# A change to a kernel

A Trainium2 kernel in raw Bass. Each change is traced through the code before it is run; then its result is given, and at the end why.

## The inputs

From the reference program:

~~~python
kernel_name = 'mk_adj_ffn_d1_adj_r2_1599d5'
~~~

The reference program's inputs, by name, type and shape:

~~~text
x: float32 [8, 1024, 128]
adj: float32 [8, 1024, 1024]
L0_gnn_epsilon: float32 []
L0_gnn_W1: float32 [128, 512]
L0_gnn_b1: float32 [512]
L0_gnn_rms_weight: float32 [512]
L0_gnn_W2: float32 [512, 128]
L0_gnn_b2: float32 [128]
L0_ffn_Wg: float32 [8, 128]
L0_ffn_bg: float32 [8]
L0_ffn_W1: float32 [8, 512, 128]
L0_ffn_b1: float32 [8, 512]
L0_ffn_W2: float32 [8, 128, 512]
L0_ffn_b2: float32 [8, 128]
~~~

## The kernel

This version passes the check below. Parts that the changes do not touch are left out, as marked.

~~~python
from contextlib import ExitStack
import numpy as np
import concourse.bass as bass
from concourse import mybir
FP32 = mybir.dt.float32
FP32R = mybir.dt.float32r
BF16 = mybir.dt.bfloat16
I32 = mybir.dt.int32
ALU = mybir.AluOpType
ACT = mybir.ActivationFunctionType
AX = mybir.AxisListType
P = 128
TILE = 256
def build(nc, x, adj, eps, W1, b1, rms_w, W2, b2, Wg, bg, F1, fb1, F2, fb2, out):
    B, N, D = x.shape
    H = W1.shape[1]
    E = Wg.shape[0]
    TOK = B * N
    NT = TOK // P
    TPB = N // P
    GT = 4
    GTOK = GT * P
    NG = NT // GT
    GPB = TPB // GT
    assert GPB == 2
    HC = H // P
    J = TILE // P
    NTILE = (2 * TOK + E * (TILE - 1)) // TILE
    MAXT = -(-TOK // TILE)
    R = TOK + TILE
    SPARE = NTILE - -(-2 * TOK // TILE)
    ID, GAP, CHOICE = D, D + 1, D + 2
    ROW = D + 3
    CB1, CB2 = 0, HC
    BROW = CB2 + D
    BIG = 3.0e38
    slots = nc.dram_tensor("slots", [E * R + SPARE * TILE, ROW], FP32, kind="Internal").ap()
    ctx = ExitStack()
    with ctx:
        def sb(name, shape, dt=FP32):
            return ctx.enter_context(nc.sbuf_tensor(name, shape, dt))
        def sem(name):
            return ctx.enter_context(nc.semaphore(name))
# ... lines 44 to 48 left out
        xn_hi = sb("xn_hi", [P, TPB, D], FP32R)
        xn_lo = sb("xn_lo", [P, TPB, D], FP32R)
        aggT_hi = sb("aggT_hi", [P, GTOK], FP32R)
        aggT_lo = sb("aggT_lo", [P, GTOK], FP32R)
        hb = sb("hb", [P, GT, H])
        hn = sb("hn", [P, GT, H])
        siluT = sb("siluT", [P, HC, GTOK])
        rows = [sb(f"rows{i}", [P, 2, GT, ROW]) for i in range(2)]
        xn2T = sb("xn2T", [P, GTOK])
        W1e_hi = sb("W1e_hi", [P, E, H], FP32R)
        W1e_lo = sb("W1e_lo", [P, E, H], FP32R)
        W1cur = [sb(f"W1cur{i}", [P, 2, H], FP32R) for i in range(2)]
        W2e = sb("W2e", [P, E, H])
        biases = sb("biases", [P, E, BROW])
        W1_hi = sb("W1_hi", [P, H], FP32R)
        W1_lo = sb("W1_lo", [P, H], FP32R)
        W2s = sb("W2s", [P, HC, D])
        b1s = sb("b1s", [P, H])
        b2s = sb("b2s", [P, D])
        bgs = sb("bgs", [P, E])
        epss = sb("epss", [P, 1])
        NS = HC + E * HC + E
# ... lines 71 to 102 left out
        both = sb("both", [P, GT + 1, E], BF16)
        base = sb("base", [P, E])
        base0 = sb("base0", [P, E])
        place = sb("place", [P, GT, E])
        picked = sb("picked", [P, 2, GT, E])
        dest = [sb(f"dest{i}", [P, 2, GT], I32) for i in range(2)]
        step_k = sb("step_k", [1, E, MAXT])
        t_cnt = sb("t_cnt", [1, E])
        t_gt = sb("t_gt", [1, E, MAXT])
        t_nt = sb("t_nt", [1, E])
        upto = sb("upto", [1, E, E])
        t_m = sb("t_m", [1, E, E])
        t_end = sb("t_end", [1, E])
        t_idx = sb("t_idx", [1, NTILE, E])
        t_ge = sb("t_ge", [1, NTILE, E])
        t_gn = sb("t_gn", [1, NTILE, E])
        t_e = sb("t_e", [1, NTILE])
        t_s = sb("t_s", [1, NTILE])
        t_o = sb("t_o", [1, NTILE])
        table = sb("table", [1, 2, NTILE], I32)
        tail = sb("tail", [1, E], I32)
        share = [sb(f"share{i}", [P, J]) for i in range(4)]
        share_e = [sb(f"share_e{i}", [P, J]) for i in range(4)]
        share_n = [sb(f"share_n{i}", [P, J]) for i in range(4)]
        share_d = [sb(f"share_d{i}", [P, J]) for i in range(4)]
        goes = [sb(f"goes{i}", [P, J], I32) for i in range(4)]
        F1raw = adj_in[0][:, :, :].rearrange("p a n -> p (a n)").rearrange("p (c d) -> p c d", d=D)
        F2raw = adj_in[1][:, :, :].rearrange("p a n -> p (a n)").rearrange("p (e h) -> p e h", h=H)
        hT = [a[:, :, :].rearrange("p t h -> p (t h)")[:, 0:HC * TILE].rearrange("p (c t) -> p c t", c=HC)
              for a in (hb, hn)]
        xeT_hi = [a[:, 0:TILE] for a in adjT_hi]
        xeT_lo = [a[:, 0:TILE] for a in adjT_lo]
        W1_raw = hb[:, 0, :]
        flat = [a[:, :, :].rearrange("p a n -> p (a n)") for a in adj_in]
        at = iter(range(0, flat[0].shape[1], J * D))
# ... lines 138 to 142 left out
        def bank(name):
            return ctx.enter_context(nc.psum_tensor(name, [P, 512], FP32))
        ps_t = [bank(f"ps_t{i}") for i in range(2)]
# ... lines 146 to 200 left out
        s_dve = sem("dve_order")
        s_act = sem("act_order")
        s_pool = sem("pool_order")
        s_turn = sem("pool_turns")
        s_dve2 = sem("dve_share_order")
        s_turn_dve = sem("dve_turns")
        s_spare = sem("spare_rows_filled")
        s_tails = sem("tails_filled")
        s_table = sem("table_ready")
        s_wT = sem("weights_transposed")
        s_wTa = sem("weights_copied_act")
        s_wTd = sem("weights_copied_dve")
        s_fb1c = sem("fb1_copied")
        s_slot = [sem(f"slot_in{i}") for i in range(4)]
        s_W1cur = [sem(f"W1cur_in{i}") for i in range(2)]
        s_bias = [sem(f"biases_in{i}") for i in range(4)]
        s_eT = sem("tile_transposed")
        s_eTh = sem("xeT_hi_ready")
        s_eTc = sem("xeT_lo_ready")
# ... lines 220 to 224 left out
        s_ye = sem("ye_ready")
        s_ysc = [sem(f"results_scattered{i}") for i in range(4)]
        s_exp = sem("share_exp_ready")
        s_share = sem("share_ready")
# ... lines 229 to 233 left out
        def wait(eng, s, v):
            if not (isinstance(v, int) and v <= 0):
                eng.wait_ge(s, v)
        class Order:
            def __init__(self, eng, s, links):
                self.eng, self.s, self.links, self.base, self.k = eng, s, links, 0, 0
            def step(self, base):
                self.base, self.k = base, 0
            def link(self, ins):
                self.k += 1
                ins.then_inc(self.s, 1)
                self.eng.wait_ge(self.s, self.base + self.k)
            def end(self):
                assert self.k <= self.links, self.k
                if self.k < self.links:
                    self.eng.sem_inc(self.s, self.links - self.k)
        def first_part(eng, step, last):
            def peeled(g):
                step(g, g % 2, g // 2)
            for g in range(4):
                peeled(g)
            with eng.Fori(2, B - 1) as b:
                for par in range(2):
                    step(b * 2 + par, par, b)
            for g in range(NG - 2, last + 1):
                peeled(g)
        def has(g, lag):
            return not isinstance(g, int) or 0 <= g - lag < NG
        LOOPED = (NTILE - 4) // 4
        def second_part(eng, step, lag):
            for t in range(4):
                step(t, t)
            with eng.Fori(1, 1 + LOOPED) as i:
                for k in range(4):
                    step(i * 4 + k, k)
            for t in range(4 + 4 * LOOPED, NTILE + lag):
                step(t, t % 4)
        def live(t, lag):
            return not isinstance(t, int) or 0 <= t - lag < NTILE
        def turn(t, k, n):
            return (t - k % n) // n if isinstance(t, int) else None
        block = ctx.enter_context(nc.Block())
        def fill_tails(eng, experts):
            for e in experts:
                row = eng.value_load(tail[0:1, e:e + 1], min_val=e * R, max_val=e * R + TOK)
                eng.dma_start(slots[bass.ds(row, TILE), :].rearrange("(p j) c -> p j c", j=J),
                              pad_rows[:, :, :]).then_inc(s_tails, 16)
        @block.sync
        def _(sp):
            sp.dma_start(epss[:, :], eps.to_broadcast([P, 1])).then_inc(s_eps, 16)
# ... lines 284 to 289 left out
            def load_group(b):
                for par in range(2):
                    g = b * 2 + par
                    sp.wait_ge(s_tp, b * (2 * TPB) + (par - 1) * TPB)
                    src = adj_g[g] if isinstance(g, int) else adj_g[bass.ds(g, 1)].rearrange("o p t m -> (o p) t m")
                    sp.dma_start(adj_in[par][:, :, :], src).then_inc(s_adj[par], 16)
                    if has(g, 4):
                        store_x1(g - 4)
            def store_x1(q):
                sp.wait_ge(s_x1, q + 1)
                a, z = q * GT, (q + 1) * GT
                dst, src = ((out_t[:, a:z, :], x_all[:, a:z, :]) if isinstance(q, int) else
                            (out_t[:, bass.ds(a, GT), :], x_all[:, bass.ds(a, GT), :]))
                sp.dma_start(dst, src).then_inc(s_stored, 16)
            load_group(1)
            with sp.Fori(2, B) as b:
# ... lines 306 to 317 left out
            sp.wait_ge(s_scat[1], 16 * GT * NG)
            sp.wait_ge(s_wTa, 2 * E)
            sp.wait_ge(s_wTd, E)
            sp.wait_ge(s_fb1c, 1)
            sp.wait_ge(s_fb2, 16)
            def load(t, k):
                expert = sp.value_load(table[0:1, 0, bass.ds(t, 1)], min_val=0, max_val=E - 1)
                first = sp.value_load(table[0:1, 1, bass.ds(t, 1)], min_val=0,
                                      max_val=E * R + (SPARE - 1) * TILE)
                wait(sp, s_eT, t - 3)
                wait(sp, s_goes, t - 3)
                wait(sp, s_share, t - 3)
                sp.dma_start(slot[k][:, :, :], slots[bass.ds(first, TILE), :]
                             .rearrange("(p j) c -> p j c", j=J)).then_inc(s_slot[k], 16)
                wait(sp, s_l1, 4 * (t - 1))
                for half, w in enumerate((W1e_hi, W1e_lo)):
                    sp.dma_start(W1cur[k % 2][:, half, :].bitcast(FP32),
                                 w[:, bass.ds(expert, 1), :].rearrange("p o w -> p (o w)").bitcast(FP32)
                                 ).then_inc(s_W1cur[k % 2], 16)
                wait(sp, s_reluA, 2 * (t - 3))
                wait(sp, s_reluD, 2 * (t - 3))
                wait(sp, s_yb, t - 3)
                sp.dma_start(bcur[k],
                             biases[:, bass.ds(expert, 1), :].rearrange("p o w -> p (o w)")
                             ).then_inc(s_bias[k], 16)
            second_part(sp, load, 0)
        @block.tensor
        def _(pe):
            pe.wait_ge(s_ident, 1)
            def expert_weights(e):
# ... lines 348 to 352 left out
                for c in range(HC):
                    ins = pe.transpose(ps_t[0][:, c * P:(c + 1) * P], F1raw[:, e * HC + c, :], ident[:, :])
                ins.then_inc(s_wT, 1)
                wait(pe, s_wTa, 2 * e)
                for c in range(HC):
                    ins = pe.transpose(ps_t[1][:, c * P:(c + 1) * P], F2raw[:, e, c * P:(c + 1) * P], ident[:, :])
                ins.then_inc(s_wT, 1)
            def three_passes(out_, w_hi, w_lo, m_hi, m_lo, start, stop):
                pe.matmul(out_, w_hi, m_hi, start=start, stop=False)
                pe.matmul(out_, w_hi, m_lo, start=False, stop=False)
                return pe.matmul(out_, w_lo, m_hi, start=False, stop=stop)
            def transpose_rows(buf, m):
                for j in range(GT):
                    ins = pe.transpose(ps_t[m % 2][:, j * P:(j + 1) * P],
                                       adj_in[buf][:, j, m * P:(m + 1) * P], ident[:, :])
                ins.then_inc(s_tp, 1)
# ... lines 369 to 371 left out
            def step(g, par, b):
                def M(m):
# ... lines 374 to 387 left out
                    elif isinstance(g, int) and g == NG and m % 2 == 0:
                        expert_weights(m // 2)
                def first_layer(tiles):
                    q = g - 1
                    for j in tiles:
                        if j < 2:
                            wait(pe, s_silu, 4 * q - 1 + j)
                        else:
                            pe.wait_ge(s_hb, 4 * q + j - 1)
                        js = slice(j * P, (j + 1) * P)
                        three_passes(ps_h[j % 2][:, :], aggT_hi[:, js], aggT_lo[:, js], W1_hi[:, :], W1_lo[:, :],
                                     start=True, stop=True).then_inc(s_h, 1)
                def transpose_hidden(chunks):
                    q = g - 1
                    for c in chunks:
                        if c >= 2:
                            pe.wait_ge(s_silu, 4 * q + c - 1)
                        for j in range(GT):
                            ins = pe.transpose(ps_h[c % 2][:, j * P:(j + 1) * P],
                                               hn[:, j, c * P:(c + 1) * P], ident[:, :])
                        ins.then_inc(s_hT, 1)
# ... lines 409 to 479 left out
            def expert_of(t):
                return pe.value_load(table[0:1, 0, bass.ds(t, 1)], min_val=0, max_val=E - 1)
            def of(w, expert):
                return w[:, bass.ds(expert, 1), :].rearrange("p o w -> p (o w)")
            pe.wait_ge(s_table, 1)
            pe.wait_ge(s_wTa, 2 * E)
            pe.wait_ge(s_wTd, E)
            def tile(t, k):
                if live(t, 0):
                    pe.wait_ge(s_slot[k], 16 * (t // 4 + 1) if isinstance(t, int) else t * 4 + (16 - 4 * k))
                    wait(pe, s_eTc, t - 1)
                    for j in range(J):
                        ins = pe.transpose(ps_e[k % 2][:, j * P:(j + 1) * P], slot[k][:, j, 0:D], ident[:, :])
                    ins.then_inc(s_eT, 1)
                if live(t, 1):
                    u, ku = t - 1, (k - 1) % 4
                    pe.wait_ge(s_eTc, u + 1)
                    pe.wait_ge(s_bias[ku],
                               16 * (u // 4 + 1) if isinstance(u, int) else u * 4 + (16 - 4 * ku))
                    pe.wait_ge(s_W1cur[ku % 2],
                               32 * (u // 2 + 1) if isinstance(u, int) else u * 16 + (32 - 16 * (ku % 2)))
                    for c in range(HC):
                        wait(pe, s_reluD if c % 2 else s_reluA, 2 * (u - 1) + c // 2 + 1)
                        cs = slice(c * P, (c + 1) * P)
                        three_passes(ps_1[c][:, 0:TILE], W1cur[ku % 2][:, 0, cs], W1cur[ku % 2][:, 1, cs],
                                     xeT_hi[ku % 2], xeT_lo[ku % 2], start=True, stop=True).then_inc(s_l1, 1)
                if live(t, 2):
                    u, ku = t - 2, (k - 2) % 4
                    pe.wait_ge(s_reluA, 2 * u + 2)
                    pe.wait_ge(s_reluD, 2 * u + 2)
                    wait(pe, s_yb, u - 1)
                    expert = expert_of(u)
                    for j in range(J):
                        for c in range(HC):
                            ins = pe.matmul(ps_2[ku % 2][:, j * P:(j + 1) * P], hT[ku % 2][:, c, j * P:(j + 1) * P],
                                            of(W2e, expert)[:, c * D:(c + 1) * D],
                                            start=(c == 0), stop=(c == HC - 1))
                    ins.then_inc(s_l2, 1)
            second_part(pe, tile, 2)
        @block.scalar
        def _(act):
# ... lines 521 to 523 left out
            act.dma_start(small[HC + E * HC:NS, :], Wg[:, :]).then_inc(s_const, 16)
            act.dma_start(W1_raw, W1[:, :]).then_inc(s_const, 16)
            act.dma_start(b1s[:, :], b1[None, :].to_broadcast([P, H])).then_inc(s_const, 16)
            act.dma_start(b2s[:, :], b2[None, :].to_broadcast([P, D])).then_inc(s_const, 16)
            act.dma_start(bgs[:, :], bg[None, :].to_broadcast([P, E])).then_inc(s_const, 16)
            act.dma_start(W2s[:, 0:2, :], W2[0:H // 2, :].rearrange("(c p) d -> p c d", p=P)).then_inc(s_const, 16)
            act.dma_start(W2s[:, 2:4, :], W2[H // 2:H, :].rearrange("(c p) d -> p c d", p=P)).then_inc(s_const, 16)
            act.dma_start(biases[:, :, CB2:CB2 + D], fb2[None, :, :].to_broadcast([P, E, D])).then_inc(s_fb2, 16)
            def copy_weights(e):
                for i, dst in enumerate((W1e_hi, W2e)):
                    act.wait_ge(s_wT, 2 * e + i + 1)
                    act.activation(dst[:, e, :], ps_t[i][:, :], ACT.Copy).then_inc(s_wTa, 1)
            def normalise(b, half):
                if half == 0:
                    act.wait_ge(s_rs1, b + 1)
                    wait(act, s_xl, b * 2)
                for j in range(half * GT, (half + 1) * GT):
                    t = b * TPB + j
                    src = x_all[:, t, :] if isinstance(t, int) else x_all[:, bass.ds(t, 1), :].rearrange("p o d -> p (o d)")
                    ins = act.activation(xn[:, j, :], src, ACT.Identity, bias=shift1[:, j:j + 1], scale=rstd1[:, j:j + 1])
                ins.then_inc(s_xn, 1)
            def high_half(b, i):
                act.wait_ge(s_xn, b * 2 + i + 1)
                h = slice(i * (TPB // 2), (i + 1) * (TPB // 2))
                act.activation(xn_hi[:, h, :], xn[:, h, :], ACT.Copy).then_inc(s_xh, 1)
            def high_part(n, m):
                act.wait_ge(s_tp, n + 1)
                act.activation(adjT_hi[m % 2][:, :], ps_t[m % 2][:, :], ACT.Copy).then_inc(s_hi, 1)
            for i in range(2):
                normalise(0, i)
# ... lines 554 to 556 left out
            def step(g, par, b):
                def evac(m):
                    if has(g, 0 if m < TPB else -1):
                        high_part(TPB * g + m, m)
                    elif isinstance(g, int) and g == NG and m % 2 == 0:
                        copy_weights(m // 2 - 1)
                def square(j):
                    if has(g, 1):
                        if j == 0:
                            wait(act, s_rms, g - 1)
                            wait(act, s_hT, 4 * (g - 1))
                        act.wait_ge(s_hb, 4 * (g - 1) + j + 1)
                        act.activation(hn[:, j, :], hb[:, j, :], ACT.Square,
                                       accum_out=ss[:, j:j + 1]).then_inc(s_ss, 1)
                def silu(c):
                    if has(g, 1):
                        if c == 0:
                            wait(act, s_y, g - 1)
                        act.wait_ge(s_hT, 4 * (g - 1) + c + 1)
                        act.activation(siluT[:, c, :], ps_h[c % 2][:, :], ACT.Silu,
                                       scale=rmsT[:, c:c + 1]).then_inc(s_silu, 1)
# ... lines 578 to 590 left out
                if has(g, 2):
                    q = g - 2
                    act.wait_ge(s_xT, q + 1)
                    wait(act, s_gate, q)
                    act.activation(xn2T[:, :], ps_y[:, :], ACT.Copy).then_inc(s_xTc, 1)
                if isinstance(g, int) and g == 0:
                    act.wait_ge(s_const, 16 * 9)
                    act.activation(W1_hi[:, :], W1_raw, ACT.Copy).then_inc(s_W1h, 1)
                if isinstance(g, int) and g == 1:
                    act.wait_ge(s_smallc, 1)
                    act.activation(biases[:, :, CB1:CB1 + HC], fb1T.rearrange("p (e c) -> p e c", c=HC),
                                   ACT.Copy).then_inc(s_fb1c, 1)
                if has(g, 1):
                    act.wait_ge(s_rms, g)
# ... lines 605 to 620 left out
                if has(g, 0):
                    act.wait_ge(s_mm, TPB * g + TPB)
                    act.activation(aggT_hi[:, :], ps_agg[par][:, :], ACT.Copy).then_inc(s_aggh, 1)
                if has(g, 2):
                    q = g - 2
                    act.wait_ge(s_row1, q + 1)
                    act.activation(rows[par][:, 1, :, 0:D], rows[par][:, 0, :, 0:D], ACT.Copy).then_inc(s_row2, 1)
                if isinstance(g, int) and g == NG + 1:
                    copy_weights(6)
# ... lines 630 to 635 left out
            def tile(t, k):
                if live(t, 0):
                    act.wait_ge(s_eT, t + 1)
                    wait(act, s_l1, 4 * (t - 1))
                    act.activation(xeT_hi[k % 2], ps_e[k % 2][:, 0:TILE], ACT.Copy).then_inc(s_eTh, 1)
                    act.wait_ge(s_slot[k], 16 * (t // 4 + 1) if isinstance(t, int) else t * 4 + (16 - 4 * k))
                    wait(act, s_share, t - 3)
                    act.activation(share_e[k][:, :], slot[k][:, :, GAP], ACT.Exp).then_inc(s_exp, 1)
                if live(t, 1):
                    u, ku = t - 1, (k - 1) % 4
                    for c in (0, 2):
                        act.wait_ge(s_l1, 4 * u + c + 1)
                        wait(act, s_l2, u - 1)
                        act.activation(hT[ku % 2][:, c, :], ps_1[c][:, 0:TILE], ACT.Relu,
                                       bias=bcur[ku][:, CB1 + c:CB1 + c + 1]).then_inc(s_reluA, 1)
                if live(t, 2):
                    u, ku = t - 2, (k - 2) % 4
                    act.wait_ge(s_share, u + 1)
                    act.wait_ge(s_yb, u + 1)
                    wait(act, s_ysc[ku], (u // 4) * 16 * J if isinstance(u, int) else (u - ku) * (4 * J))
                    for j in range(J):
                        ins = act.activation(ye[ku][:, j, :], yb[ku % 2][:, j, :], ACT.Copy, scale=share[ku][:, j:j + 1])
                    ins.then_inc(s_ye, 1)
            second_part(act, tile, 2)
        @block.gpsimd
        def _(pool):
            order = Order(pool, s_pool, 6)
            order.step(0)
            pool.memset(ident[:, :], 0.0)
# ... lines 665 to 670 left out
            order.link(pool.memset(ones[:, :], 1.0))
            pool.affine_select(out=ident[:, :], in_=ident[:, :], compare_op=ALU.not_equal, fill=1.0, base=0,
                               pattern=[[-1, P]], channel_multiplier=1).then_inc(s_ident, 1)
            pool.affine_select(out=earlier[:, :], in_=earlier[:, :], compare_op=ALU.is_gt, fill=0.0, base=0,
                               pattern=[[1, P]], channel_multiplier=-1)
            pool.iota(token_id[:, :], [[P, NT]], base=0, channel_multiplier=1,
                      allow_small_or_imprecise_dtypes=True)
            for i in range(2):
                for c in range(2):
                    pool.memset(rows[i][:, c, :, CHOICE:CHOICE + 1], float(c))
            pool.iota(falling[:, :, :], [[0, GT], [-1, E]], base=E, channel_multiplier=0,
                      allow_small_or_imprecise_dtypes=True)
            pool.iota(base0[:, :], [[R, E]], base=0, channel_multiplier=0, allow_small_or_imprecise_dtypes=True)
            pool.iota(step_k[:, :, :], [[0, E], [TILE, MAXT]], base=0, channel_multiplier=0,
                      allow_small_or_imprecise_dtypes=True)
            pool.iota(t_idx[:, :, :], [[1, NTILE], [0, E]], base=0, channel_multiplier=0,
                      allow_small_or_imprecise_dtypes=True)
            pool.iota(upto[:, :, :], [[1, E], [-1, E]], base=0, channel_multiplier=0,
                      allow_small_or_imprecise_dtypes=True)
            order.link(pool.iota(pad_rows[:, :, ID], [[1, J]], base=TOK, channel_multiplier=J,
                                 allow_small_or_imprecise_dtypes=True))
            pool.memset(both_pad := both[:, GT:GT + 1, :], 0.0).then_inc(s_made, 1)
            pool.wait_ge(s_eps, 16)
            order.link(pool.tensor_scalar(eps_ident[:, :], ident[:, :], epss[:, 0:1], 1.0, ALU.mult, ALU.mult))
            def inv_sqrt(square_, eps_, scratch, result, n, s_done):
                order.link(pool.tensor_tensor(scratch, square_, eps_[:, 0:n], ALU.add))
                pool.tensor_tensor(result, scratch, minus_half[:, 0:n], ALU.pow).then_inc(s_done, 1)
            def ln1_factors():
                order.link(pool.tensor_tensor(ve1[:, :], mv1[:, :, 1], ln_eps[:, :], ALU.add))
                order.link(pool.tensor_tensor(rstd1[:, :], ve1[:, :], minus_half[:, :], ALU.pow))
                order.link(pool.tensor_tensor(ve1[:, :], mv1[:, :, 0], rstd1[:, :], ALU.mult))
                pool.tensor_tensor(shift1[:, :], zeros[:, :], ve1[:, :], ALU.subtract).then_inc(s_rs1, 1)
            def add_eps(g, par, b):
                pool.wait_ge(s_adj[par], 16 * b + 16)
                for j in range(GT):
                    col = (par * GT + j) * P
                    pool.tensor_tensor(adj_in[par][:, j, col:col + P], adj_in[par][:, j, col:col + P],
                                       eps_ident[:, :], ALU.add).then_inc(s_epsadd, 1)
            def x_plus_b2(b):
                xv = x_all[:, bass.ds(b * TPB, TPB), :] if not isinstance(b, int) else x_all[:, b * TPB:(b + 1) * TPB, :]
                pool.tensor_tensor(xv, xv, b2s[:, None, :].broadcast_to([P, TPB, D]), ALU.add).then_inc(s_xb, 1)
            pool.wait_ge(s_mv1, 1)
            ln1_factors()
# ... lines 714 to 721 left out
            def scatter_rows(g, par, c):
                for j in range(GT):
                    pool.indirect_dma_start(
                        out=slots, out_offset=bass.IndirectOffsetOnAxis(ap=dest[1 - par][:, c, j:j + 1], axis=0),
                        in_=rows[1 - par][:, c, j, :], in_offset=None,
                        bounds_check=E * R - 1, oob_is_err=True).then_inc(s_scat[1 - par], 16)
            def step(g, par, b):
                order.step((g + 1) * 6)
                if has(g, 3):
                    pool.wait_ge(s_dest, g - 2)
                    pool.wait_ge(s_row2, g - 2)
                if has(g, 2):
                    q = g - 2
                    pool.wait_ge(s_mv2, q + 1)
                    wait(pool, s_row1, q)
                    inv_sqrt(mv2[:, :, 1], ln_eps, ve2[:, :], rstd2[:, :], GT, s_rs2)
                if has(g, 1):
                    q = g - 1
                    pool.wait_ge(s_ss, 4 * q + 4)
                    wait(pool, s_hn, q)
                    wait(pool, s_hna, q)
                    inv_sqrt(ss[:, :], rms_eps, rms_var[:, :], rms_rstd[:, :], GT, s_rms)
                if has(g, -1):
                    add_eps(g + 1, 1 - par, b + par)
                if isinstance(g, int) and g == 0:
                    pool.wait_ge(s_const, 16 * 9)
                if par == 0 and has(g, 0):
                    pool.wait_ge(s_xn, b * 2 + 2)
                    pool.sem_inc(s_turn, 1)
                    x_plus_b2(b)
                if has(g, 3):
                    for c in range(2):
                        if not (isinstance(g, int) and g == NG + 1 and c == 0):
                            scatter_rows(g, par, c)
                if isinstance(g, int) and g == NG:
                    pool.wait_ge(s_dest, g - 1)
                    pool.wait_ge(s_row2, g - 1)
                    scatter_rows(g + 1, 1 - par, 0)
                if par == 0 and has(g, -2):
                    pool.wait_ge(s_mv1, b + 2)
                    ln1_factors()
                order.end()
            first_part(pool, step, NG + 2)
            pool.wait_ge(s_stored, 16 * NG)
            pool.wait_ge(s_spare, 16 * (SPARE + 1))
            def add_results(t, k):
                if live(t, 2):
                    u, ku = t - 2, (k - 2) % 4
                    pool.wait_ge(s_ye, u + 1)
                    pool.wait_ge(s_goes, u + 1)
                    prev = u - 1
                    if not (isinstance(u, int) and u == 0):
                        pool.wait_ge(s_ysc[(ku - 1) % 4],
                                     (prev // 4 + 1) * 16 * J if isinstance(u, int)
                                     else prev * (4 * J) + (4 - (ku - 1) % 4) * (4 * J))
                    pool.sem_inc(s_turn, 1)
                    for j in range(J):
                        pool.indirect_dma_start(
                            out=out, out_offset=bass.IndirectOffsetOnAxis(ap=goes[ku][:, j:j + 1], axis=0),
                            in_=ye[ku][:, j, :], in_offset=None, bounds_check=TOK + TILE - 1,
                            compute_op=ALU.add).then_inc(s_ysc[ku], 16)
            second_part(pool, add_results, 2)
            for k in range(4):
                pool.wait_ge(s_ysc[k], 16 * J * ((NTILE + 3 - k) // 4))
        @block.vector
        def _(dve):
            order = Order(dve, s_dve, 22)
            order.step(0)
            def token_tile(t):
                return x_all[:, t, :] if isinstance(t, int) else x_all[:, bass.ds(t, 1), :].rearrange("p o d -> p (o d)")
            def ln1_stats(b, half):
                for j in range(half * GT, (half + 1) * GT):
                    ins = dve.bn_stats(st1[:, j, :], token_tile(b * TPB + j))
                order.link(ins)
            def ln1_aggregate(b):
                for j in range(TPB):
                    ins = dve.bn_aggr(mv1[:, j, :], st1[:, j, :])
                ins.then_inc(s_mv1, 1)
# ... lines 800 to 803 left out
            dve.wait_ge(s_made, 1)
            dve.tensor_copy(base[:, :], base0[:, :])
            dve.tensor_scalar(upto[:, :, :], upto[:, :, :], 0.0, None, ALU.is_ge)
            def low_half(b, i):
                dve.wait_ge(s_xh, b * 2 + i + 1)
                h = slice(i * (TPB // 2), (i + 1) * (TPB // 2))
                dve.tensor_tensor(xn_lo[:, h, :], xn[:, h, :], xn_hi[:, h, :].bitcast(FP32),
                                  ALU.subtract).then_inc(s_xl, 1)
            def low_part(n, m):
                dve.wait_ge(s_hi, n + 1)
                dve.tensor_tensor(adjT_lo[m % 2][:, :], ps_t[m % 2][:, :], adjT_hi[m % 2][:, :].bitcast(FP32),
                                  ALU.subtract).then_inc(s_lo, 1)
            def low_weights(e):
                dve.wait_ge(s_wTa, 2 * e + 1)
                dve.tensor_tensor(W1e_lo[:, e, :], ps_t[0][:, :], W1e_hi[:, e, :].bitcast(FP32),
                                  ALU.subtract).then_inc(s_wTd, 1)
            low_half(0, 0)
            low_half(0, 1)
            low_part(0, 0)
            low_part(1, 1)
            order.end()
            def step(g, par, b):
                order.step((g + 1) * 22)
                def evac(m):
                    if has(g, 0 if m < TPB else -1):
                        low_part(TPB * g + m, m)
                    elif isinstance(g, int) and g == NG and m % 2 == 0:
                        low_weights(m // 2 - 1)
                def add_b1(tiles):
                    if has(g, 1):
                        for j in tiles:
                            dve.wait_ge(s_h, 4 * (g - 1) + j + 1)
                            dve.tensor_tensor(hb[:, j, :], ps_h[j % 2][:, :], b1s[:, :], ALU.add).then_inc(s_hb, 1)
                def best(c, src):
                    order.link(dve.reduce_max(top[:, c, :], src[:, :, :], AX.X))
                    order.link(dve.tensor_tensor(tied[:, :, :], src[:, :, :],
                                                 top[:, c, :, None].broadcast_to([P, GT, E]), ALU.is_equal))
                    order.link(dve.tensor_tensor(tied[:, :, :], tied[:, :, :], falling[:, :, :], ALU.mult))
                    order.link(dve.reduce_max(first_of[:, c, :], tied[:, :, :], AX.X))
                    order.link(dve.tensor_tensor(onehot[:, c, :, :], falling[:, :, :],
                                                 first_of[:, c, :, None].broadcast_to([P, GT, E]), ALU.is_equal))
# ... lines 845 to 863 left out
                if has(g, 2):
                    q = g - 2
                    wait(dve, s_scat[par], (q // 2) * 128 if isinstance(q, int) else (q - par) * 64)
                    ids = token_id[:, q * GT:(q + 1) * GT] if isinstance(q, int) else token_id[:, bass.ds(q * GT, GT)]
                    dve.tensor_copy(rows[par][:, :, :, ID], ids[:, None, :].broadcast_to([P, 2, GT]))
# ... lines 869 to 880 left out
                if par == 0 and has(g, -2):
                    if isinstance(b, int) and b <= 1:
                        dve.wait_ge(s_xs if b == 0 else s_xr, 16)
                    ln1_stats(b + 1, 0)
                if has(g, 1):
# ... lines 886 to 899 left out
                if has(g, 2):
                    order.link(dve.scalar_tensor_tensor(rest[:, :, :], onehot[:, 0, :, :], -BIG, score[:, :, :],
                                                        ALU.mult, ALU.add))
                    best(1, rest)
                    dve.tensor_tensor(both[:, 0:GT, :], onehot[:, 0, :, :], onehot[:, 1, :, :], ALU.add).then_inc(s_both, 1)
                    order.link(dve.tensor_tensor(rows[par][:, :, :, GAP], top[:, 1, None, :].broadcast_to([P, 2, GT]),
                                                 top[:, 0, None, :].broadcast_to([P, 2, GT]), ALU.subtract))
# ... lines 907 to 918 left out
                if has(g, 2):
                    q = g - 2
                    dve.wait_ge(s_rank, q + 1)
                    order.link(dve.tensor_tensor(place[:, :, :], ps_g[:, 0:GT * E].rearrange("p (t e) -> p t e", e=E),
                                                 base[:, None, :].broadcast_to([P, GT, E]), ALU.add))
                    dve.tensor_tensor(base[:, :], base[:, :], ps_g[:, GT * E:(GT + 1) * E], ALU.add).then_inc(s_base, 1)
                    order.link(dve.tensor_tensor(picked[:, :, :, :], onehot[:, :, :, :],
                                                 place[:, None, :, :].broadcast_to([P, 2, GT, E]), ALU.mult))
                    wait(dve, s_scat[par], (q // 2) * 128 if isinstance(q, int) else (q - par) * 64)
                    with nc.allow_low_precision(reason="sums of whole numbers below 2**24, one of them not zero"):
                        dve.tensor_reduce(dest[par][:, :, :].rearrange("p c t -> p (c t)"),
                                          picked[:, :, :, :].rearrange("p c t e -> p (c t) e"),
                                          AX.X, ALU.add).then_inc(s_dest, 1)
                if par == 0 and has(g, -2):
                    ln1_aggregate(b + 1)
                if has(g, 1):
# ... lines 935 to 937 left out
                    xv = x_all[:, q * GT:(q + 1) * GT, :] if isinstance(q, int) else x_all[:, bass.ds(q * GT, GT), :]
                    dve.tensor_tensor(xv, ps_y[:, :].rearrange("p (t d) -> p t d", d=D), xv, ALU.add).then_inc(s_x1, 1)
                if isinstance(g, int) and g == 0:
                    dve.wait_ge(s_smallT, 1)
# ... lines 942 to 946 left out
            dve.wait_ge(s_base, NG)
            dve.tensor_copy(tail[:, :], base[0:1, :])
            order.link(dve.tensor_tensor(t_cnt[:, :], base[0:1, :], base0[0:1, :], ALU.subtract))
            order.link(dve.tensor_tensor(t_gt[:, :, :], t_cnt[:, :, None].broadcast_to([1, E, MAXT]), step_k[:, :, :], ALU.is_gt))
            order.link(dve.tensor_reduce(t_nt[:, :], t_gt[:, :, :], AX.X, ALU.add))
            order.link(dve.tensor_tensor(t_m[:, :, :], t_nt[:, None, :].broadcast_to([1, E, E]), upto[:, :, :], ALU.mult))
            order.link(dve.tensor_reduce(t_end[:, :], t_m[:, :, :], AX.X, ALU.add))
            order.link(dve.tensor_tensor(t_ge[:, :, :], t_idx[:, :, :], t_end[:, None, :].broadcast_to([1, NTILE, E]), ALU.is_ge))
            order.link(dve.tensor_tensor(t_gn[:, :, :], t_ge[:, :, :], t_nt[:, None, :].broadcast_to([1, NTILE, E]), ALU.mult))
            dve.tensor_reduce(t_e[:, :], t_ge[:, :, :], AX.X, ALU.add)
            order.link(dve.tensor_reduce(t_s[:, :], t_gn[:, :, :], AX.X, ALU.add))
            order.link(dve.tensor_tensor(t_o[:, :], t_idx[:, :, 0], t_s[:, :], ALU.subtract))
            order.link(dve.tensor_scalar(t_o[:, :], t_o[:, :], float(TILE), None, ALU.mult))
            dve.scalar_tensor_tensor(table[:, 1, :], t_e[:, :], float(R), t_o[:, :], ALU.mult, ALU.add)
            dve.tensor_scalar(table[:, 0, :], t_e[:, :], float(E - 1), None, ALU.min).then_inc(s_table, 1)
            order.end()
            low_weights(6)
            low_weights(7)
            ps_e = [ps_t[0], ps_t[1]]
            ps_1 = [ps_agg[0], ps_h[0], ps_h[1], ps_agg[1]]
            ps_2 = [ps_y, ps_g]
            shares = Order(dve, s_dve2, 2)
            def tile(t, k):
                if live(t, 0):
                    dve.wait_ge(s_eT, t + 1)
                    wait(dve, s_ysc[k], (t // 4) * 16 * J if isinstance(t, int) else (t - k) * (4 * J))
                    dve.tensor_copy(goes[k][:, :], slot[k][:, :, ID]).then_inc(s_goes, 1)
                    dve.wait_ge(s_eTh, t + 1)
                    dve.tensor_tensor(xeT_lo[k % 2], ps_e[k % 2][:, 0:TILE],
                                      xeT_hi[k % 2].bitcast(FP32), ALU.subtract).then_inc(s_eTc, 1)
                    shares.step(t * 2)
                    dve.wait_ge(s_exp, t + 1)
                    dve.tensor_scalar(share_d[k][:, :], share_e[k][:, :], 1.0, None, ALU.add)
                    shares.link(dve.scalar_tensor_tensor(share_n[k][:, :], share_e[k][:, :], -1.0, slot[k][:, :, CHOICE],
                                                         ALU.add, ALU.mult))
                    shares.link(dve.reciprocal(share_d[k][:, :], share_d[k][:, :]))
                    wait(dve, s_ye, t - 3)
                    dve.scalar_tensor_tensor(share[k][:, :], share_n[k][:, :], 1.0, share_d[k][:, :],
                                             ALU.add, ALU.mult).then_inc(s_share, 1)
                if live(t, 1):
                    u, ku = t - 1, (k - 1) % 4
                    for c in (1, 3):
                        dve.wait_ge(s_l1, 4 * u + c + 1)
                        wait(dve, s_l2, u - 1)
                        dve.tensor_scalar(hT[ku % 2][:, c, :], ps_1[c][:, 0:TILE],
                                          bcur[ku][:, CB1 + c:CB1 + c + 1], 0.0,
                                          ALU.add, ALU.max).then_inc(s_reluD, 1)
                if live(t, 2):
                    u, ku = t - 2, (k - 2) % 4
                    dve.wait_ge(s_l2, u + 1)
                    wait(dve, s_ye, u - 1)
                    dve.tensor_tensor(yb[ku % 2][:, :, :], ps_2[ku % 2][:, 0:TILE].rearrange("p (j d) -> p j d", d=D),
                                      bcur[ku][:, None, CB2:CB2 + D].broadcast_to([P, J, D]), ALU.add).then_inc(s_yb, 1)
            second_part(dve, tile, 2)
_INS = ["x", "adj", "L0_gnn_epsilon", "L0_gnn_W1", "L0_gnn_b1", "L0_gnn_rms_weight", "L0_gnn_W2", "L0_gnn_b2",
        "L0_ffn_Wg", "L0_ffn_bg", "L0_ffn_W1", "L0_ffn_b1", "L0_ffn_W2", "L0_ffn_b2"]
def kernel(**inputs):
# ... lines 1004 to 1007 left out
    for name in _INS:
# ... lines 1009 to 1012 left out
        args.append(nc.dram_tensor(f"in_{name}", a.shape, mybir.dt.from_np(a.dtype), kind="ExternalInput").ap())
    shape = inputs["x"].shape
    tokens = shape[0] * shape[1]
    args.append(nc.dram_tensor("out_0", (tokens + TILE, shape[2]), FP32, kind="ExternalOutput").ap())
# ... lines 1017 to 1020 left out
~~~

## The check

Each version is built for the chip and then run in the instruction-level simulator with its race detector on. The run must end, and the outputs must be finite and agree with the reference within bounds. A version can fail by a data race, a semaphore race, a deadlock, NaN or inf, wrong values, a read of memory that it has not written, or a refusal by the build. The simulator fills memory that was never written with NaN and refuses most reads of bytes that still belong to an earlier tile.

## Change 1, to the kernel above

~~~diff
--- before.py
+++ after.py
@@ -55,8 +55,7 @@
         siluT = sb("siluT", [P, HC, GTOK])
         rows = [sb(f"rows{i}", [P, 2, GT, ROW]) for i in range(2)]
         xn2T = sb("xn2T", [P, GTOK])
-        W1e_hi = sb("W1e_hi", [P, E, H], FP32R)
-        W1e_lo = sb("W1e_lo", [P, E, H], FP32R)
+        W1e = sb("W1e", [P, E, 2, H], FP32R)
         W1cur = [sb(f"W1cur{i}", [P, 2, H], FP32R) for i in range(2)]
         W2e = sb("W2e", [P, E, H])
         biases = sb("biases", [P, E, BROW])
@@ -114,12 +113,15 @@
         t_m = sb("t_m", [1, E, E])
         t_end = sb("t_end", [1, E])
         t_idx = sb("t_idx", [1, NTILE, E])
-        t_ge = sb("t_ge", [1, NTILE, E])
-        t_gn = sb("t_gn", [1, NTILE, E])
+        t_ge, t_gn = (hb[0:1, 2 * i:2 * i + 2, :].rearrange("o a h -> o (a h)")[:, 0:NTILE * E]
+                      .rearrange("o (t e) -> o t e", e=E) for i in range(2))
         t_e = sb("t_e", [1, NTILE])
         t_s = sb("t_s", [1, NTILE])
         t_o = sb("t_o", [1, NTILE])
+        t_new = sb("t_new", [1, NTILE])
+        before = sb("before", [1, -(-NTILE // 4), 4])
         table = sb("table", [1, 2, NTILE], I32)
+        earlier_adds = sb("earlier_adds", [1, NTILE], I32)
         tail = sb("tail", [1, E], I32)
         share = [sb(f"share{i}", [P, J]) for i in range(4)]
         share_e = [sb(f"share_e{i}", [P, J]) for i in range(4)]
@@ -207,6 +209,7 @@
         s_spare = sem("spare_rows_filled")
         s_tails = sem("tails_filled")
         s_table = sem("table_ready")
+        s_adds = sem("earlier_adds_ready")
         s_wT = sem("weights_transposed")
         s_wTa = sem("weights_copied_act")
         s_wTd = sem("weights_copied_dve")
@@ -330,10 +333,9 @@
                 sp.dma_start(slot[k][:, :, :], slots[bass.ds(first, TILE), :]
                              .rearrange("(p j) c -> p j c", j=J)).then_inc(s_slot[k], 16)
                 wait(sp, s_l1, 4 * (t - 1))
-                for half, w in enumerate((W1e_hi, W1e_lo)):
-                    sp.dma_start(W1cur[k % 2][:, half, :].bitcast(FP32),
-                                 w[:, bass.ds(expert, 1), :].rearrange("p o w -> p (o w)").bitcast(FP32)
-                                 ).then_inc(s_W1cur[k % 2], 16)
+                sp.dma_start(W1cur[k % 2][:, :, :].bitcast(FP32),
+                             W1e[:, bass.ds(expert, 1), :, :].rearrange("p o s w -> p (o s) w").bitcast(FP32)
+                             ).then_inc(s_W1cur[k % 2], 16)
                 wait(sp, s_reluA, 2 * (t - 3))
                 wait(sp, s_reluD, 2 * (t - 3))
                 wait(sp, s_yb, t - 3)
@@ -497,7 +499,7 @@
                     pe.wait_ge(s_bias[ku],
                                16 * (u // 4 + 1) if isinstance(u, int) else u * 4 + (16 - 4 * ku))
                     pe.wait_ge(s_W1cur[ku % 2],
-                               32 * (u // 2 + 1) if isinstance(u, int) else u * 16 + (32 - 16 * (ku % 2)))
+                               16 * (u // 2 + 1) if isinstance(u, int) else u * 8 + (16 - 8 * (ku % 2)))
                     for c in range(HC):
                         wait(pe, s_reluD if c % 2 else s_reluA, 2 * (u - 1) + c // 2 + 1)
                         cs = slice(c * P, (c + 1) * P)
@@ -530,9 +532,9 @@
             act.dma_start(W2s[:, 2:4, :], W2[H // 2:H, :].rearrange("(c p) d -> p c d", p=P)).then_inc(s_const, 16)
             act.dma_start(biases[:, :, CB2:CB2 + D], fb2[None, :, :].to_broadcast([P, E, D])).then_inc(s_fb2, 16)
             def copy_weights(e):
-                for i, dst in enumerate((W1e_hi, W2e)):
+                for i, dst in enumerate((W1e[:, e, 0, :], W2e[:, e, :])):
                     act.wait_ge(s_wT, 2 * e + i + 1)
-                    act.activation(dst[:, e, :], ps_t[i][:, :], ACT.Copy).then_inc(s_wTa, 1)
+                    act.activation(dst, ps_t[i][:, :], ACT.Copy).then_inc(s_wTa, 1)
             def normalise(b, half):
                 if half == 0:
                     act.wait_ge(s_rs1, b + 1)
@@ -685,6 +687,8 @@
                       allow_small_or_imprecise_dtypes=True)
             pool.iota(t_idx[:, :, :], [[1, NTILE], [0, E]], base=0, channel_multiplier=0,
                       allow_small_or_imprecise_dtypes=True)
+            pool.iota(before[:, :, :], [[16 * J, -(-NTILE // 4)], [0, 4]], base=1, channel_multiplier=0,
+                      allow_small_or_imprecise_dtypes=True)
             pool.iota(upto[:, :, :], [[1, E], [-1, E]], base=0, channel_multiplier=0,
                       allow_small_or_imprecise_dtypes=True)
             order.link(pool.iota(pad_rows[:, :, ID], [[1, J]], base=TOK, channel_multiplier=J,
@@ -764,16 +768,22 @@
             first_part(pool, step, NG + 2)
             pool.wait_ge(s_stored, 16 * NG)
             pool.wait_ge(s_spare, 16 * (SPARE + 1))
+            pool.wait_ge(s_adds, 1)
             def add_results(t, k):
                 if live(t, 2):
                     u, ku = t - 2, (k - 2) % 4
                     pool.wait_ge(s_ye, u + 1)
                     pool.wait_ge(s_goes, u + 1)
-                    prev = u - 1
+                    first_two = isinstance(u, int) and u < 2
                     if not (isinstance(u, int) and u == 0):
-                        pool.wait_ge(s_ysc[(ku - 1) % 4],
+                        need = pool.value_load(earlier_adds[0:1, bass.ds(u - 1, 1)], min_val=1,
+                                               max_val=16 * J * (NTILE // 4 + 1))
+                        pool.wait_ge(s_ysc[(ku - 1) % 4], need)
+                    if not first_two:
+                        prev = u - 2
+                        pool.wait_ge(s_ysc[(ku - 2) % 4],
                                      (prev // 4 + 1) * 16 * J if isinstance(u, int)
-                                     else prev * (4 * J) + (4 - (ku - 1) % 4) * (4 * J))
+                                     else prev * (4 * J) + (4 - (ku - 2) % 4) * (4 * J))
                     pool.sem_inc(s_turn, 1)
                     for j in range(J):
                         pool.indirect_dma_start(
@@ -815,7 +825,7 @@
                                   ALU.subtract).then_inc(s_lo, 1)
             def low_weights(e):
                 dve.wait_ge(s_wTa, 2 * e + 1)
-                dve.tensor_tensor(W1e_lo[:, e, :], ps_t[0][:, :], W1e_hi[:, e, :].bitcast(FP32),
+                dve.tensor_tensor(W1e[:, e, 1, :], ps_t[0][:, :], W1e[:, e, 0, :].bitcast(FP32),
                                   ALU.subtract).then_inc(s_wTd, 1)
             low_half(0, 0)
             low_half(0, 1)
@@ -959,6 +969,11 @@
             order.link(dve.tensor_scalar(t_o[:, :], t_o[:, :], float(TILE), None, ALU.mult))
             dve.scalar_tensor_tensor(table[:, 1, :], t_e[:, :], float(R), t_o[:, :], ALU.mult, ALU.add)
             dve.tensor_scalar(table[:, 0, :], t_e[:, :], float(E - 1), None, ALU.min).then_inc(s_table, 1)
+            order.link(dve.tensor_tensor(t_new[:, :], t_s[:, :], t_idx[:, :, 0], ALU.is_equal))
+            order.link(dve.tensor_tensor(t_new[:, :], t_new[:, :], t_ge[:, :, E - 1], ALU.max))
+            dve.scalar_tensor_tensor(earlier_adds[:, 0:NTILE - 1], t_new[:, 1:NTILE], float(16 * J - 1),
+                                     before[:, :, :].rearrange("o a k -> o (a k)")[:, 0:NTILE - 1],
+                                     ALU.mult, ALU.add).then_inc(s_adds, 1)
             order.end()
             low_weights(6)
             low_weights(7)
~~~

### Trace

1. The diff, in order.
- `W1e_hi`, `W1e_lo` become one `W1e` [P, E, 2, H], the same bytes.
- `t_ge`, `t_gn` become views of partition 0 of `hb`.
- New `t_new`, `before`, `earlier_adds`, and semaphore `s_adds`.
- SP loads `W1cur` with one DMA (+16, was +32), and the PE threshold on `s_W1cur` is halved.
- `copy_weights` and `low_weights` address `W1e`.
- Pool gets an iota into `before` and a wait on `s_adds`. `add_results` loads its threshold for tile u-1 from `earlier_adds` and gains a wait for tile u-2.
- DVE adds three instructions after `s_table`.

2. `W1e`. ACT writes `W1e[:, e, 0, :]`, DVE writes `W1e[:, e, 1, :]`, and SP waits `s_wTa` 2E and `s_wTd` E before reading. Source `p (o s) w` is [P, 2, H], the shape of `W1cur[k % 2]`. Half 0 is high and half 1 low, as `three_passes` takes them. Partitions stay in dim 0. Correct.

3. Count on `s_W1cur`. u=0 needs 16, and u=1 needs 16 on the other semaphore. In the loop, u=4 (ku=0) gives 32+16=48=16*3, and u=5 (ku=1) gives 40+8=48, also three loads. The next load on a parity waits `s_l1 >= 4*(t-1)`, so its predecessor has been consumed. Balanced.

4. Size of the views. `F1raw` and D=P=128 give H=512 with HC=4; E is 8, since `low_weights(7)` is the last. Each view offers 2*H=1024 elements. NTILE depends on B. B=8 gives TOK=8192, NTILE=71 and 568 elements, which fits. B=16 would give 1080 elements, but `x_all` would then take 64 KiB beside roughly 160 KiB of other buffers, so that size is implausible. B=8 is used below.

5. Does `t_ge` overwrite live `hb`? The last readers of `hb` are the squares and the hidden-row scaling of group NG-1. Those feed `hn`, the PE transposes, silu, `ps_y`, x1 and the gate, then `s_rank`. DVE waits `s_rank` for q=NG-1 before `s_base` reaches NG. Some of these lines are left out, but the printed ends of the chain put every use of `hb` before it.

6. Does phase two overwrite `t_ge` before its late read? `hT[0]` covers `hb` elements 0..1023, and `s_table` fires before `t_ge[:, :, E - 1]` is read. ACT's first relu into `hT[0]` waits `s_l1 >= 1`. PE reaches that matmul only after `s_eTc >= 1`. DVE increments `s_eTc` in `tile(0, 0)`, after the linked `t_new` instruction has completed. This closes on `pe.wait_ge(s_eTc, u + 1)`.

7. DVE additions. `t_s` was completed by a link, `t_idx` lies behind `s_made`, and both writes to `t_new` are linked before their readers. `before` is written by Pool ahead of the linked `pad_rows` iota and the `s_made` increment. Its shape is [1, 18, 4] and the slice takes 70 elements. Two more links make 12 in the printed table section, within 22. Engine and dtypes match the existing table writes.

8. Values. `before[prev]` is 32*(prev//4)+1 with J=2. A tile that begins an expert has `t_s == t`, and a spare tile has `t_ge[E-1]=1`; both add 31. So a new expert gives 32*(prev//4+1), the old full count. A continuing tile gives 32*(prev//4)+1. The last read is prev=69: 17*32+1 or 576, inside max_val 32*18. Entry 70 is unwritten and never read.

9. Could relaxed ordering lose additions? The Trainium skill's DMA page says an accumulate beside another access of the same bytes can lose a write. Tiles of one expert name different tokens, and only its last tile has pads, whose ids TOK..TOK+255 are distinct. At an expert boundary u waits for all of u-1 and u-2, and u-3 was completed before u-1 was issued. Spare tiles always wait fully. Destination rows in flight are disjoint, so the sums hold.

10. Reuse of `ye` and `goes`. ACT and DVE wait `s_ysc[k]` for 32*(t//4), every add of tile t-4. Final waits are full: for k=0, 32*18. For u-2 in the loop, u=4, ku=0: prev=2 gives 32+32... the expression is 2*8+(4-2)*8=32, which is the full count for tile 2. Those waits hold.

11. Deadlock? `s_adds` is produced before DVE's `tile(0)` and needs nothing from Pool's second part. Each tile's waits point to earlier adds. No cycle.

12. What meets the partial wait? Take u=1 continuing the expert of tile 0. Pool issued two indirect DMAs for tile 0, j=0 and j=1, each `.then_inc(s_ysc[0], 16)`, with nothing between them. Then it executes `pool.wait_ge(s_ysc[0], 1)`. If j=0 finishes first the value is 16 by j=0; if j=1 finishes first it is 16 by j=1. Either satisfies the wait. The old 32 needed both.

13. Does one Pool queue order the two? The DMA page says DMAs through one engine or queue are not ordered in completion, that nothing orders DMAs across the 16 engines, and that only the full count says data has landed. The increments of j=0 and j=1 are therefore unordered. The surrounding kernel keeps one semaphore per in-flight slot (`s_slot`, `s_bias`, `s_ysc`) and waits for full batches, so no printed wait in it relied on a part of such a batch.

14. A middle trip. u=5 with prev=4: threshold 33. Value 32 is settled by tile 0, and tile 4's two DMAs race to 48. The same ambiguity arises at each continuing tile. With 64 or more full tiles over 8 experts, some expert must have several, so the case occurs on every schedule.

15. Weighing. Layout, values, aliasing and addition order all hold. The remaining fault is the wait at 32q+1, which two unordered increments can meet; a detector of semaphore races is expected to report it, first at an early continuing tile. It does no harm to the sums, so a detector that treats increments of one Pool queue as ordered, and each as landing at once, would let the version pass. The forecast is a semaphore race, with a pass as the alternative.

Verdict before the run: it fails with a semaphore race (chance of passing: 42 in 100).

### Result

The version failed with a semaphore race.

~~~text
SemaphoreRace: Pool (I-4238) waits for semaphore $186 results_scattered0 >= 1, which can be met by Pool (I-4222) (incremented it to 16) and also by Pool (I-4225) (incremented it to 32): on hardware the wait may pass after either.
~~~

## Trying a fix

Step 12 found this fault: I-4222 and I-4225 are tile 0's two adds (16, 32), and I-4238 is tile 1's wait for 1. The repair must count none of tile u-1 when its expert continues, and all 32 otherwise; both thresholds come from `before` and the multiplier.

~~~diff
--- before.py
+++ after.py
@@ -688,5 +688,5 @@
             pool.iota(t_idx[:, :, :], [[1, NTILE], [0, E]], base=0, channel_multiplier=0,
                       allow_small_or_imprecise_dtypes=True)
-            pool.iota(before[:, :, :], [[16 * J, -(-NTILE // 4)], [0, 4]], base=1, channel_multiplier=0,
+            pool.iota(before[:, :, :], [[16 * J, -(-NTILE // 4)], [0, 4]], base=0, channel_multiplier=0,
                       allow_small_or_imprecise_dtypes=True)
             pool.iota(upto[:, :, :], [[1, E], [-1, E]], base=0, channel_multiplier=0,
@@ -777,5 +777,5 @@
                     first_two = isinstance(u, int) and u < 2
                     if not (isinstance(u, int) and u == 0):
-                        need = pool.value_load(earlier_adds[0:1, bass.ds(u - 1, 1)], min_val=1,
+                        need = pool.value_load(earlier_adds[0:1, bass.ds(u - 1, 1)], min_val=0,
                                                max_val=16 * J * (NTILE // 4 + 1))
                         pool.wait_ge(s_ysc[(ku - 1) % 4], need)
@@ -972,5 +972,5 @@
             order.link(dve.tensor_tensor(t_new[:, :], t_s[:, :], t_idx[:, :, 0], ALU.is_equal))
             order.link(dve.tensor_tensor(t_new[:, :], t_new[:, :], t_ge[:, :, E - 1], ALU.max))
-            dve.scalar_tensor_tensor(earlier_adds[:, 0:NTILE - 1], t_new[:, 1:NTILE], float(16 * J - 1),
+            dve.scalar_tensor_tensor(earlier_adds[:, 0:NTILE - 1], t_new[:, 1:NTILE], float(16 * J),
                                      before[:, :, :].rearrange("o a k -> o (a k)")[:, 0:NTILE - 1],
                                      ALU.mult, ALU.add).then_inc(s_adds, 1)
~~~

A continuing tile now waits for 32*(prev//4), which only batches finished before tile u-1 was issued supply; a new expert still waits for 32 more. Two adjacent tiles of one expert can be in flight together, on distinct rows, and the wait for tile u-2 bounds this. The new risks are a register wait for 0 at tiles 1 to 4, and a fault in the later tiles that the early stop hid. A pass is likelier. Chance of passing: 77 in 100.

The patched version passed the check.

The pass confirms that the thresholds 32*(prev//4) and 32*(prev//4+1) cure the fault, and that the check accepts a wait for 0; the patched version was not run on a chip. Nothing of the change is given up: adjacent tiles of one expert may still overlap, at tiles 1 to 4 as well. The try's "must count none" is too strong: counting all 32 would also end the race, at the cost of that overlap.

## Why change 1 failed

A threshold on a DMA semaphore has to be one that no unordered increment can meet in another's place. The check's message states the rule; the Trainium skill's DMA page supports it, since nothing orders DMAs across the 16 engines, and only full counts mean landed data. Before the change Pool waited for the whole batch of tile u-1, so no count inside a batch was ever a threshold.

On a chip, only the checker objects, by the code (not run): the partial wait protects nothing. Tiles of one expert write different rows, an expert boundary waits in full, and reuse of `ye` and `goes` rests on full-batch waits.

The trace in hindsight. The forecast was right. Steps 12 and 13 decided it. Step 14 is false in "With 64 or more full tiles": at B=8, 64 or more tiles hold rows, but with 8 partly filled last tiles as few as 57 are full. Its conclusion survives. Step 10 says "prev=2 gives 32+32", which is 32, as the same line then finds. Step 5 rests partly on left-out lines. The result settles step 15's doubt: the checker does not treat increments from one Pool queue as ordered. In the patched version the values of step 8 for a continuing tile fall by 1, and those for a new expert stay.

To carry over. When a change lowers a wait on a DMA semaphore to a loaded or computed threshold, work out the value for each case and check that it is zero or equals the total after a whole batch, where a batch is the DMAs that nothing orders among themselves. A value inside such a batch can be met by more than one of them, even where the wait guards no data. Any increment that the wait does not count must also be ordered after the wait or after the increments that it counts, as tile u-1's are here.
